# A change to a kernel

A Trainium2 kernel in Tile. Each change is traced through the code before it is run; then its result is given, and at the end why.

## The inputs

From the reference program:

~~~python
kernel_name = 'mk_decoder_postln_d1_seqx_r4_461b4e'
~~~

The reference program's inputs, by name, type and shape:

~~~text
x: float32 [8, 256, 256]
ctx_1024: float32 [8, 256, 256]
L0_attn_diff: float32 [4, 256, 256]
L0_attn_h_in_proj_w: float32 [1024, 256]
L0_attn_h_conv_w: float32 [512, 4]
L0_attn_h_conv_b: float32 [512]
L0_attn_h_x_proj_w: float32 [48, 512]
L0_attn_h_dt_proj_w: float32 [512, 16]
L0_attn_h_dt_proj_b: float32 [512]
L0_attn_h_A_log: float32 [512, 16]
L0_attn_h_D_param: float32 [512]
L0_attn_h_out_proj_w: float32 [256, 512]
L0_attn_d_in_proj_w: float32 [1024, 256]
L0_attn_d_conv_w: float32 [512, 4]
L0_attn_d_conv_b: float32 [512]
L0_attn_d_x_proj_w: float32 [48, 512]
L0_attn_d_dt_proj_w: float32 [512, 16]
L0_attn_d_dt_proj_b: float32 [512]
L0_attn_d_A_log: float32 [512, 16]
L0_attn_d_D_param: float32 [512]
L0_attn_d_out_proj_w: float32 [256, 512]
L0_xattn_Wq: float32 [256, 256]
L0_xattn_bq: float32 [256]
L0_xattn_Wk: float32 [256, 256]
L0_xattn_bk: float32 [256]
L0_xattn_Wv: float32 [256, 256]
L0_xattn_bv: float32 [256]
L0_xattn_Wo: float32 [256, 256]
L0_xattn_bo: float32 [256]
L0_xattn_W1: float32 [256, 1024]
L0_xattn_b1: float32 [1024]
L0_xattn_W2: float32 [1024, 256]
L0_xattn_b2: float32 [256]
L0_xattn_ln1_g: float32 [256]
L0_xattn_ln1_b: float32 [256]
L0_xattn_ln2_g: float32 [256]
L0_xattn_ln2_b: float32 [256]
L0_ffn_router_w: float32 [160, 256]
L0_ffn_expert_bias: float32 [160]
L0_ffn_w_gate: float32 [160, 128, 256]
L0_ffn_w_down: float32 [160, 256, 128]
L0_ffn_w_gate_shared: float32 [128, 256]
L0_ffn_w_down_shared: float32 [256, 128]
~~~

## The kernel

This version passes the check below. Parts that the changes do not touch are left out, as marked.

~~~python
from contextlib import ExitStack
import concourse.bass as bass
import concourse.tile as tile
from concourse import mybir
from concourse.bass_types import dram_disjoint_views
from concourse.masks import make_identity
from concourse._compat import with_exitstack
F32 = mybir.dt.float32
AF = mybir.ActivationFunctionType
ALU = mybir.AluOpType
AX = mybir.AxisListType
P = 128
B, S, D = 8, 256, 256
KD = D // P
TT = S // P
DI = 512
KI = DI // P
NS = 16
RK = 16
NTAP = 4
FF = 1024
KF = FF // P
NE = 160
TOPK = 8
ROUTED_SCALE = 2.5
EPS = 1e-5
NR = 4
NG = NS // NR
CH = P // NR
NC = DI // CH
NP = NC // 2
PAIRS = 4
LEAD = 3
NT = 512
T = B * S
NTT = T // P
FIRST_ROWS = 5
FIRST = 56
LANES = 8
MOST = -(-(T * TOPK // P + NE) // LANES) * LANES
FEW = 32
PER = P // FEW
SHARED = 18
USUAL = T * TOPK // P + 2 * LANES - FIRST
CAP = 1600
OVER = -(-(T * TOPK // P + T * TOPK // CAP) // LANES) * LANES
FILLS = 16
W = D + 2
BIG = 1 << 20
C_CONVW = 0
C_CONVB = C_CONVW + KI * NTAP
C_DTB = C_CONVB + KI
C_D = C_DTB + KI
C_ALOG = C_D + KI
C_BQ = C_ALOG + NC * NG
C_BK = C_BQ + KD
# ... lines 57 to 59 left out
C_BV = C_H1 + KD
C_END = C_BV + KD
R_BO, R_B2, R_G1, R_H1, R_G2, R_H2 = (i * D for i in range(6))
R_EB = 6 * D
R_END = R_EB + NE
@with_exitstack
def decoder_layer(
    ctx: ExitStack,
    tc: tile.TileContext,
    x: bass.AP,
# ... lines 70 to 85 left out
):
    nc = tc.nc
    PSUM = bass.MemoryType.PSUM
    I32 = mybir.dt.int32
    keep = ctx.enter_context(tc.tile_pool(name="keep", bufs=1))
    pools = {}
    small = ctx.enter_context(tc.tile_pool(name="small", bufs=4))
    dram = ctx.enter_context(tc.tile_pool(name="dram", bufs=1, space=bass.MemoryType.DRAM))
    ident = keep.tile([P, P], F32, name="ident")
    make_identity(nc, ident)
    eps = keep.tile([P, 1], F32, name="eps")
    nc.vector.memset(eps, EPS)
    x3_d = dram.tile([T, D], F32, name="x3_d")
    x3t_d = dram.tile([P, KD, B * S], F32, name="x3t_d")
    y_d = dram.tile([T * TOPK, D], F32, name="y_d")
    pairs_d = dram.tile([NE * CAP, W], F32, name="pairs_d")
    over_d = dram.tile([NE * (T - CAP), W], F32, name="over_d")
    info_d = dram.tile([P, NTT, TOPK, 2], F32, name="info_d")
    pair_views = dram_disjoint_views(pairs_d, NTT * TOPK + 1)
    over_views = dram_disjoint_views(over_d, NTT * TOPK)
    y_views = dram_disjoint_views(y_d, FIRST + MOST + OVER + SHARED)
    so_far = keep.tile([P, NE], F32, name="so_far")
    nc.gpsimd.iota(so_far, pattern=[[T // P, NE]], base=0, channel_multiplier=0, allow_small_or_imprecise_dtypes=True)
    tiny = keep.tile([P, 1], F32, name="tiny")
    nc.vector.memset(tiny, 1e-9 / ROUTED_SCALE)
    expert_no = keep.tile([P, NE], F32, name="expert_no")
    nc.gpsimd.iota(expert_no, pattern=[[1, NE]], base=0, channel_multiplier=0, allow_small_or_imprecise_dtypes=True)
    part_no = keep.tile([P, 1], F32, name="part_no")
    nc.gpsimd.iota(part_no, pattern=[[0, 1]], base=0, channel_multiplier=1, allow_small_or_imprecise_dtypes=True)
    few_no = keep.tile([P, 1], F32, name="few_no")
    for q in range(PER):
        nc.vector.tensor_scalar_add(few_no[q * FEW : (q + 1) * FEW], part_no[q * FEW : (q + 1) * FEW], float(-q * FEW))
    minus_one = keep.tile([P, 1], F32, name="minus_one")
    nc.vector.memset(minus_one, -1.0)
    turn = keep.tile([P, 2, -(-MOST // P)], I32, name="turn")
    nc.gpsimd.iota(turn, pattern=[[0, 2], [P, turn.shape[-1]]], base=0, channel_multiplier=1)
    nc.vector.tensor_single_scalar(turn[:, 0, :], turn[:, 0, :], LANES - 1, op=ALU.bitwise_and)
    nc.vector.tensor_single_scalar(turn[:, 1, :], turn[:, 1, :], LANES.bit_length() - 1, op=ALU.logical_shift_right)
    lane_step = keep.tile([P, 2, turn.shape[-1]], F32, name="lane_step")
    nc.vector.tensor_copy(lane_step, turn)
    ones = keep.tile([P, P], F32, name="ones")
    nc.vector.memset(ones, 1.0)
    before_me = keep.tile([P, P], F32, name="before_me")
    nc.gpsimd.affine_select(
        out=before_me, in_=ones, pattern=[[1, P]], compare_op=ALU.is_gt, fill=0.0, base=0, channel_multiplier=-1
    )
    def bank(name):
        return pools["ps"].tile([P, NT], F32, tag="ps", name=name)
    in_act = [""]
    def tables(name):
        if in_act[0] != name:
            nc.scalar.preload_act_table_set(name)
        in_act[0] = name
    def exps():
        tables("natural_log_exp_and_others")
    silus = "silu_and_others"
    def moments(src, name):
        n = src.shape[1]
        st = small.tile([P, n, 6], F32, tag="st", name=f"st_{name}")
        mv = small.tile([P, n, 2], F32, tag="mv", name=f"mv_{name}")
        for c in range(n):
            nc.vector.bn_stats(st[:, c, :], src[:, c, :])
        for c in range(n):
            nc.vector.bn_aggr(mv[:, c, :], st[:, c, :])
        return mv
    def normed(dst, src, mv, name):
        n = src.shape[1]
        rs = small.tile([P, n], F32, tag="rs", name=f"rs_{name}")
        nm = small.tile([P, n], F32, tag="nm", name=f"nm_{name}")
        nb = small.tile([P, n], F32, tag="nb", name=f"nb_{name}")
        exps()
        nc.scalar.activation(rs, mv[:, :, 1], AF.Ln, bias=eps)
        nc.scalar.activation(rs, rs, AF.Exp, scale=-0.5)
        nc.scalar.activation(nm, mv[:, :, 0], AF.Identity, scale=-1.0)
        for c in range(n):
            nc.scalar.activation(nb[:, c : c + 1], nm[:, c : c + 1], AF.Identity, scale=rs[:, c : c + 1])
        for c in range(n):
            nc.scalar.activation(
                dst[:, c, :], src[:, c, :], AF.Identity, bias=nb[:, c : c + 1], scale=rs[:, c : c + 1]
            )
    def layernorm(dst, src, name):
        normed(dst, src, moments(src, name), name)
    def turned(src, name):
        pt = bank(f"pt_{name}").rearrange("p (k t) -> p k t", k=KD)
        for k in range(KD):
            for c in range(TT):
                nc.tensor.transpose(pt[:, k, c * P : (c + 1) * P], src[:, c, k * P : (k + 1) * P], ident)
        return pt
    def mid(row, n):
        return row[:, None, :].to_broadcast([P, n, row.shape[-1]])
    lst = ctx.enter_context(tc.tile_pool(name="lst", bufs=1))
    with ExitStack() as first:
        wts = first.enter_context(tc.tile_pool(name="wts", bufs=1))
        scan = ctx.enter_context(ExitStack())
        m1 = scan.enter_context(tc.tile_pool(name="m1", bufs=1, side="right"))
        m2 = scan.enter_context(tc.tile_pool(name="m2", bufs=2, side="right"))
        m4 = scan.enter_context(tc.tile_pool(name="m4", bufs=PAIRS, side="right"))
        m5 = scan.enter_context(tc.tile_pool(name="m5", bufs=5, side="right"))
        pools["ps"] = first.enter_context(tc.tile_pool(name="ps_rest", bufs=2, space=PSUM))
        ps_head = scan.enter_context(tc.tile_pool(name="ps_head", bufs=1, space=PSUM, side="right"))
        held = scan.enter_context(tc.tile_pool(name="held", bufs=1, space=PSUM, side="right"))
        a1 = first.enter_context(tc.tile_pool(name="a1", bufs=1))
        a2 = first.enter_context(tc.tile_pool(name="a2", bufs=2))
        dr = first.enter_context(tc.tile_pool(name="dr", bufs=2, space=bass.MemoryType.DRAM))
        def weight(src, k, n, name):
            t = wts.tile([P, k, n], F32, name=name)
            nc.sync.dma_start(t, src.rearrange("(k p) n -> p k n", p=P))
            return t
        xt = wts.tile([P, KD, S], F32, name="xt")
        def load_x(b):
            nc.sync.dma_start(xt, x_t[:, b, :].rearrange("(k p) t -> p k t", p=P))
        cv = wts.tile([P, C_END], F32, name="cv")
        nc.sync.dma_start(cv, cols)
        load_x(0)
        in_x = weight(in_w[0], KD, DI, "in_x")
        in_z = weight(in_w[1], KD, DI, "in_z")
        xp_sb = weight(xp_w, KI, RK + 2 * NS, "xp_sb")
        dt_sb = wts.tile([RK, DI], F32, name="dt_sb")
        nc.sync.dma_start(dt_sb, dt_w)
        out_sb = weight(out_w, KI, D, "out_sb")
        rv = wts.tile([P, R_END], F32, name="rv")
        nc.sync.dma_start(rv, rows.partition_broadcast(P))
        wq, wk, wv, wo = (weight(attn_w[i], KD, D, f"attn_w{i}") for i in range(4))
        w1_sb = weight(w1, KD, FF, "w1_sb")
        w2_sb = weight(w2, KF, D, "w2_sb")
        rt_sb = weight(router, KD, NE, "rt_sb")
        no_pair = a1.tile([P, TOPK, W], F32, tag="rows8_1", name="no_pair")[:, 0, :]
        nc.vector.memset(no_pair, 0.0)
        nc.vector.memset(no_pair[:, D : D + 1].bitcast(I32), BIG)
        nc.scalar.dma_start(y_d[0:1, 0:1], no_pair[0:1, 0:1])
        def fill(i):
            n = NE // FILLS
            v = pairs_d.rearrange("(e p) w -> p e w", e=NE)[:P, i * n : (i + 1) * n, :]
            nc.scalar.dma_start(v, no_pair[:, None, :].to_broadcast([P, n, W]))
        na = wts.tile([P, NC * NG], F32, name="na")
        exps()
# ... lines 222 to 224 left out
        diag = wts.tile([P, KI, P], F32, name="diag")
        for k in range(KI):
            nc.vector.tensor_scalar_mul(diag[:, k, :], ident, cv[:, C_D + k : C_D + k + 1])
        over = wts.tile([P, CH], F32, name="over")
        nc.vector.tensor_add(over, ident[:, :CH], ident[:, CH : 2 * CH])
        for r in range(2, NR):
            nc.vector.tensor_add(over, over, ident[:, r * CH : (r + 1) * CH])
        decay = [held.tile([P, NG // 2, S], F32, name=f"decay{j}") for j in range(2)]
        for t in decay:
            nc.vector.memset(t[:, :, 0:1], 0.0)
        states = held.tile([P, NG, S], F32, name="states")
        states_f = states.rearrange("p g t -> p (g t)")
        ya = held.tile([P, 2, S], F32, name="ya")
        def head(b, made):
            t = made["t"] = {}
            def bank(name):
                return ps_head.tile([P, NT], F32, tag="ps_head", name=name)
# ... lines 242 to 284 left out
        def projected(bank, b, w, j, name):
            pj = bank(f"{name}_{b}_{j}").rearrange("p (e t) -> p e t", e=2)
            for e in range(2):
                o = (2 * j + e) * P
                for k in range(KD):
                    nc.tensor.matmul(pj[:, e, :], w[:, k, o : o + P], xt[:, k, :], start=(k == 0), stop=(k == KD - 1))
            return pj
        def tap_now(b, j, t):
            if j == 0:
                t["u"] = m2.tile([P, KI, S], F32, tag="u", name=f"u_{b}")
            for e in range(2):
                k = 2 * j + e
                nc.scalar.activation(
                    t["u"][:, k, :], t["pj", j][:, e, :], AF.Identity, bias=cv[:, C_CONVB + k : C_CONVB + k + 1],
                    scale=cv[:, C_CONVW + (k + 1) * NTAP - 1 : C_CONVW + (k + 1) * NTAP],
                )
        def taps_before(b, j, e, t):
            k, u = 2 * j + e, t["u"]
            for i in range(NTAP - 1):
                late = NTAP - 1 - i
                nc.vector.scalar_tensor_tensor(
                    u[:, k, late:], t["pj", j][:, e, : S - late],
                    cv[:, C_CONVW + k * NTAP + i : C_CONVW + k * NTAP + i + 1], u[:, k, late:], ALU.mult, ALU.add,
                )
        def gate_part(b, j, pz, t):
            if j == 0:
                t["sz"] = m2.tile([P, KI, S], F32, tag="sz", name=f"sz_{b}")
            nc.scalar.copy(t["sz"][:, 2 * j : 2 * j + 2, :], pz)
        def steps_b_c(bank, b, t):
            px = bank(f"px_{b}")
            for k in range(KI):
                nc.tensor.matmul(
                    px[: RK + 2 * NS, :S], xp_sb[:, k, :], t["u"][:, k, :], start=(k == 0), stop=(k == KI - 1)
                )
            return px
        def b_c(b, t, made):
            t["xd"] = m1.tile([RK + 2 * NS, S], F32, tag="xd", name=f"xd_{b}")
            nc.scalar.copy(t["xd"], t["px"][: RK + 2 * NS, :S])
            bc_d = dr.tile([2, NS, S], F32, tag="bc_d", name=f"bc_d_{b}")
            nc.sync.dma_start(bc_d.rearrange("a n t -> (a n) t"), t["xd"][RK:, :])
            made["bc"] = [m2.tile([P, NG, S], F32, tag=f"bc{a}", name=f"bc{a}_{b}") for a in range(2)]
            made["bc_d"] = bc_d
            for n in ("v", "e", "delta"):
                t[n] = m1.tile([P, KI, S], F32, tag=n, name=f"{n}_{b}")
            t["spread_d"] = dr.tile([2, DI, S], F32, tag="spread_d", name=f"spread_d_{b}")
        def wider(bank, b, j, t):
            pd = bank(f"pd_{b}_{j}").rearrange("p (e t) -> p e t", e=2)
            for i in range(2):
                k = 2 * j + i
                nc.tensor.matmul(pd[:, i, :], dt_sb[:, k * P : (k + 1) * P], t["xd"][:RK, :], start=True, stop=True)
            return pd
        def with_bias(b, k, pd, t):
            nc.scalar.activation(t["v"][:, k, :], pd, AF.Identity, bias=cv[:, C_DTB + k : C_DTB + k + 1])
        def exp_of(part, t):
            nc.scalar.activation(t["e"][:, part], t["e"][:, part], AF.Exp, scale=-1.0)
            nc.scalar.activation(t["delta"][:, part], t["e"][:, part], AF.Identity, bias=ones[:, 0:1])
        def rounding(part, t):
            e = t["e"][:, part]
            nc.vector.scalar_tensor_tensor(e, t["delta"][:, part], 1.0, e, ALU.subtract, ALU.subtract)
        def log_of(part, t):
            tables("natural_log")
            nc.scalar.activation(t["delta"][:, part], t["delta"][:, part], AF.Ln)
            exps()
        def step_sizes(part, t):
            delta = t["delta"][:, part]
            nc.vector.scalar_tensor_tensor(delta, t["v"][:, part], 0.0, delta, ALU.max, ALU.add)
        def spread_out(b, part, t, made, eng):
            eng.tensor_mul(t["v"][:, part], t["delta"][:, part], t["u"][:, part])
            for a, n in enumerate(("delta", "v")):
                d = t["spread_d"][a].rearrange("(k p) t -> p k t", p=P)
                nc.sync.dma_start(d[:, part], t[n][:, part])
            made.setdefault("spread", [])
            made.update(u=t["u"], spread_d=t["spread_d"], spread_to=part.stop)
            if "sz" in t:
                made["sz"] = t["sz"]
        def warm(n):
            for _ in range(n):
                nc.tensor.matmul(states[:, 0, :P], ident, ones, start=True, stop=True)
        def first_head(made):
            t = made["t"] = {}
# ... lines 365 to 392 left out
        def first_gate(made):
            t = made["t"]
            for j in range(KI // 2):
                yield 1 + 3 * j, 1
                pz = projected(bank, 0, in_z, j, "pz")
                yield 3 + 3 * j, 0
                gate_part(0, j, pz, t)
            load_x(1)
            tables(silus)
            nc.scalar.activation(t["sz"], t["sz"], AF.Silu)
            exps()
            made["sz"] = t["sz"]
        def rows_of(b, a, made):
            for r in range(NR):
                nc.sync.dma_start(
                    made["bc"][a][r * CH : (r + 1) * CH],
                    made["bc_d"][a].rearrange("(g r) t -> r g t", r=NR)[r].partition_broadcast(CH),
                )
        def spread(b, j, made):
            both = []
            for a, name in enumerate(("spread_delta", "spread_du")):
                t = m4.tile([P, 2, S], F32, tag=name, name=f"{name}_{b}_{j}")
                for r in range(NR):
                    nc.sync.dma_start(
                        t[r * CH : (r + 1) * CH],
                        made["spread_d"][a, 2 * j * CH : 2 * (j + 1) * CH, :].rearrange("(q i) t -> i q t", i=CH),
                    )
                both.append(t)
            made["spread"].append(both)
        def product(b, n, made):
            g = m4.tile([P, NG, S], F32, tag="g", name=f"g_{b}_{n}")
            nc.gpsimd.tensor_mul(g, made["bc"][0], mid(made["spread"][n // 2][1][:, n % 2, :], NG))
            made[n] = g.rearrange("p g t -> p (g t)")
        def decays(b, n, made, j):
            delta = made["spread"][n // 2][0]
            for e in range(NG // 2):
                g = j * (NG // 2) + e
                nc.scalar.activation(
                    decay[j][:, e, 1:], delta[:, n % 2, 1:], AF.Exp,
                    scale=na[:, n * NG + g : n * NG + g + 1],
                )
        def scans(b, n, made, j):
            part = slice(j * NT, (j + 1) * NT)
            nc.vector.tensor_tensor_scan(
                states_f[:, part], decay[j].rearrange("p g t -> p (g t)"), made[n][:, part], 0.0,
                ALU.mult, ALU.add,
            )
        def read_out(b, n, made):
            h = m5.tile([P, NG, S], F32, tag="h", name=f"h_{b}_{n}")
            nc.vector.tensor_mul(h, states, made["bc"][1])
            made["h", n] = h
        def summed(b, k, made):
            nc.tensor.matmul(
                ya[:, k % 2, :], diag[:, k, :], made["u"][:, k, :], start=True, stop=False, skip_group_check=True
            )
            hs = [made.pop(("h", k * NR + q)) for q in range(NR)]
            for g in range(NG):
                for q in range(NR):
                    nc.tensor.matmul(
                        ya[q * CH : (q + 1) * CH, k % 2, :], over, hs[q][:, g, :],
                        start=False, stop=(g == NG - 1), skip_group_check=True, tile_position=(0, q * CH),
                    )
        def gated(k, made):
            nc.vector.tensor_mul(made["sz"][:, k, :], made["sz"][:, k, :], ya[:, k % 2, :])
        def fetched(b):
            xn = a2.tile([P, TT, D], F32, tag="xn", name=f"xn_{b}")
            nc.sync.dma_start(xn, x[b].rearrange("(c p) d -> p c d", p=P))
            ct = a1.tile([P, KD, S], F32, tag="ct", name=f"ct_{b}")
            nc.sync.dma_start(ct, cx_t[:, b, :].rearrange("(k p) t -> p k t", p=P))
            cn = a2.tile([P, TT, D], F32, tag="cn", name=f"cn_{b}")
            nc.sync.dma_start(cn, cx[b].rearrange("(c p) d -> p c d", p=P))
            return xn, ct, cn
        def rest(b, sz, xn, ct, cn):
            def projected(w, src, name):
                pp = bank(f"p{name}_{b}").rearrange("p (m t) -> p m t", m=KD)
                for m in range(KD):
                    for k in range(KD):
                        nc.tensor.matmul(
                            pp[:, m, :], w[:, k, m * P : (m + 1) * P], src[:, k, :], start=(k == 0), stop=(k == KD - 1)
                        )
                return pp
            def biased(dst, pp, bias):
                for m in range(KD):
                    nc.scalar.activation(dst[:, m, :], pp[:, m, :], AF.Identity, bias=cv[:, bias + m : bias + m + 1])
                return dst
# ... lines 478 to 494 left out
            early = a1.tile([P, 4, KD, S], F32, tag="early", name=f"early_{b}")
# ... lines 496 to 512 left out
            x1t = a1.tile([P, KD, S], F32, tag="x1t", name=f"x1t_{b}")
# ... lines 514 to 530 left out
            top = small.tile([P, TT], F32, tag="top", name=f"top_{b}")
# ... lines 532 to 534 left out
            total = small.tile([P, TT], F32, tag="total", name=f"total_{b}")
# ... lines 536 to 556 left out
            at = a1.tile([P, KD, S], F32, tag="x1t", name=f"at_{b}")
# ... lines 558 to 576 left out
            x2t = a1.tile([P, KD, S], F32, tag="x2t", name=f"x2t_{b}")
# ... lines 578 to 585 left out
            ht = a1.tile([P, KF, S], F32, tag="ht", name=f"ht_{b}")
# ... lines 587 to 621 left out
            x3 = a1.tile([P, TT, D], F32, tag="x2t", name=f"x3_{b}")
            normed(x3, x2, mv, f"x3_{b}")
            nc.sync.dma_start(x3_d[b * S : (b + 1) * S, :].rearrange("(c p) d -> p c d", p=P), x3)
            rows8 = [a1.tile([P, TOPK, W], F32, tag=f"rows8_{c}", name=f"rows8_{b}_{c}") for c in range(TT)]
# ... lines 626 to 630 left out
            xt = a1.tile([P, KD, S], F32, tag="x3t", name=f"x3t_{b}")
# ... lines 632 to 642 left out
            pr = a1.tile([P, TT, NE], F32, tag="pr", name=f"pr_{b}")
# ... lines 644 to 647 left out
            chosen = a1.tile([P, TT, NE], F32, tag="chosen", name=f"chosen_{b}")
            best = small.tile([P, TT, TOPK], F32, tag="best", name=f"best_{b}")
            which = small.tile([P, TT, TOPK], mybir.dt.uint32, tag="which", name=f"which_{b}")
            whichf = small.tile([P, TT, TOPK], F32, tag="whichf", name=f"whichf_{b}")
            den = small.tile([P, TT], F32, tag="den", name=f"den_{b}")
# ... lines 653 to 677 left out
            info = small.tile([P, TT, TOPK, 2], F32, tag="info", name=f"info_{b}")
            place = small.tile([P, TT, TOPK], F32, tag="place", name=f"place_{b}")
            placei = small.tile([P, TT, TOPK], I32, tag="placei", name=f"placei_{b}")
            expert = a1.tile([P, TT, TOPK], I32, tag="expert", name=f"expert_{b}")
            late = a1.tile([P, TT, TOPK], F32, tag="late", name=f"late_{b}")
            for c in range(TT):
                at = pn[:, c * NE : (c + 1) * NE]
                key = a1.tile([P, NE], F32, tag="key", name=f"key_{b}_{c}")
# ... lines 686 to 696 left out
            for c in range(TT):
                yield 90 + c, 0
                match = a1.tile([P, TOPK, TOPK], F32, tag="match", name=f"match_{b}_{c}")
# ... lines 700 to 704 left out
                share = small.tile([P, TOPK], F32, tag="share", name=f"share_{b}_{c}")
# ... lines 706 to 710 left out
        def scatter(b, placei, rows8):
            for c in range(TT):
                for j in range(TOPK):
                    nc.gpsimd.indirect_dma_start(
                        out=pair_views[(b * TT + c) * TOPK + j],
                        out_offset=bass.IndirectOffsetOnAxis(ap=placei[:, c, j : j + 1], axis=0),
                        in_=rows8[c][:, j, :], in_offset=None, bounds_check=NE * CAP - 1, oob_is_err=False,
                    )
                    if j % 2:
                        yield
        def go(stages):
            while stages:
                try:
                    return next(stages[0])
                except StopIteration:
                    stages.pop(0)
        lists = {}
        def places(kinds):
            p = 0
            for kind in kinds:
                p += (2, 3, 1)[kind]
                yield p, kind
        def rooms(tmp, wide):
            used = {}
            def room(tag, n):
                if tag == "de":
                    return wide
                if tag not in used:
                    used[tag] = sum(w for _, w in used.values()), n
                assert used[tag][0] + n <= tmp.shape[1]
                return tmp[:, used[tag][0] : used[tag][0] + n]
            return room
        def counted(name, cnt):
            yield 1
            total = bank(f"total_{name}")[:, :NE]
            nc.tensor.matmul(total, ones, so_far, start=True, stop=True)
            yield 0
            nc.vector.scalar_tensor_tensor(cnt, expert_no, float(-T), total, ALU.mult, ALU.add)
        def whole_blocks(nblk, cnti):
            nc.vector.tensor_scalar_add(nblk, nblk, float(P - 1))
            nc.vector.tensor_copy(cnti, nblk)
            nc.vector.tensor_single_scalar(cnti, cnti, P.bit_length() - 1, op=ALU.logical_shift_right)
            nc.vector.tensor_copy(nblk, cnti)
        def added_up(ends, nblk):
            nc.vector.tensor_tensor_scan(ends, ones[:, 0:1].to_broadcast([P, NE]), nblk, 0.0, ALU.mult, ALU.add)
        def lane_of(name, kept, ends):
            leni = kept.tile([P, 1], I32, name=f"leni_{name}")
            length = kept.tile([P, 1], F32, name=f"len_{name}")
            nc.vector.tensor_scalar_add(length, ends[:, NE - 1 : NE], float(LANES - 1))
            nc.vector.tensor_copy(leni, length)
            nc.vector.tensor_single_scalar(leni, leni, LANES.bit_length() - 1, op=ALU.logical_shift_right)
            nc.vector.tensor_copy(length, leni)
            lists["len", name] = length, leni
        def listed(name, q, n, kept, room, ends, nblk, done=None, cnt=None, pitch=CAP):
            length = lists["len", name][0]
            step = lane_step[:, 1, q : q + 1]
            bn = kept.tile([P, 1], F32, name=f"bn_{name}_{q}")
            past = kept.tile([P, 1], F32, name=f"past_{name}_{q}")
# ... lines 769 to 771 left out
            val = kept.tile([P, 3], F32, name=f"val_{name}_{q}")
            of, start, again = (val[:, i : i + 1] for i in range(3))
            pre, at, end = (kept.tile([P, 1], F32, name=f"{x}_{name}_{q}") for x in ("pre", "at", "end"))
# ... lines 775 to 806 left out
            where = kept.tile([P, 2, n], I32, name=f"where_{name}_{q}")
            skip = kept.tile([P, n], I32, name=f"skip_{name}_{q}")
            of_row = kept.tile([P, n], F32, name=f"of_row_{name}_{q}") if n == P else room("of_row", n)
# ... lines 810 to 824 left out
        def listed_few(kept, room, ends, whole, cnt):
            n = SHARED * PER
            val = kept.tile([P, 3], F32, name="val_few")
            of, start, again = (val[:, i : i + 1] for i in range(3))
            at, end = (kept.tile([P, 1], F32, name=f"{x}_few") for x in ("at", "end"))
# ... lines 830 to 846 left out
            where = kept.tile([P, 2, n], I32, name="where_few")
            skip = kept.tile([P, SHARED], I32, name="skip_few")
# ... lines 849 to 853 left out
        def first_list():
            assert not scattered
            come = lst.tile([1, 2], F32, name="come")
            nc.sync.dma_start(come[:, 0:1], pairs_d[0:1, 0:1])
            room = rooms(
                *(m1.tile([P, KI, S], F32, tag=x, name=f"room_{x}").rearrange("p k t -> p (k t)") for x in "ve")
            )
            cnt, nblk, ends = (room(x, NE) for x in ("cnt", "nblk", "ends"))
            done = lists["done"] = lst.tile([P, NE], F32, name="done")
# ... lines 863 to 880 left out
        def other_list(kept):
            room = rooms(*(kept.tile([P, 3 * P], F32, name=f"room_b{i}") for i in range(2)))
            cnt, nblk, ends = (kept.tile([P, NE], F32, name=f"{x}_b") for x in ("cnt", "nblk", "ends"))
            left, whole, few, few_ends, some = (
                kept.tile([P, NE], F32, name=f"{x}_b") for x in ("left", "whole", "few", "few_ends", "some")
            )
            lefti = kept.tile([P, NE], I32, name="lefti_b")
            done, cnti = lists["done"], room("cnti", NE).bitcast(I32)
            over = lists["over"] = kept.tile([P, NE], F32, name="over")
            resti = lists["rest"] = kept.tile([P, 1], I32, name="resti")
            lists["b"] = kept, room, ends, nblk, done, cnt
            def kinds():
# ... lines 893 to 918 left out
                rest_of, most_over = (kept.tile([P, 1], F32, name=x) for x in ("rest_of", "most_over"))
# ... lines 920 to 926 left out
        def begin(stages):
            c = [now + 1, stages, None]
            chains.append(c)
            c[2] = next(stages)
        def go_on(places=1):
            nonlocal now
            for _ in range(places):
                now += 1
                while True:
                    due = [c for c in chains if c[0] + c[2][0] <= now]
                    if not due:
                        break
                    c = min(due, key=lambda c: c[2][1])
                    c[2] = next(c[1], None)
                    if c[2] is None:
                        chains.remove(c)
        E_ = mybir.EngineType
        with tc.manual_schedule(engines={E_.PE, E_.Activation, E_.DVE, E_.Pool}):
            starting = first_head(rows_made[0])
            next(starting)
            def with_values():
                pb = bank("pb")
                for k in range(KD):
                    bv = a1.tile([P, P], F32, tag="key", name=f"bv_{k}")
                    nc.vector.tensor_scalar_mul(bv, ones, cv[:, C_BV + k : C_BV + k + 1])
                    nc.tensor.matmul(pb[:, :D], bv, wo[:, k, :], start=(k == 0), stop=(k == KD - 1))
                nc.vector.tensor_add(rv[:, R_BO : R_BO + D], rv[:, R_BO : R_BO + D], pb[:, :D])
# ... lines 954 to 957 left out
            def load(upto):
                nonlocal loaded
                while loaded < min(upto, B * NP):
                    b, j = loaded // NP, loaded % NP
                    if 2 * (j + 1) > NR * rows_made[b].get("spread_to", 0):
                        break
                    if j == 0:
                        rows_of(b, 0, rows_made[b])
                    spread(b, j, rows_made[b])
                    if j == 0:
                        rows_of(b, 1, rows_made[b])
                    loaded += 1
# ... lines 970 to 1028 left out
            NX = LANES
            bw = ctx.enter_context(tc.tile_pool(name="bw", bufs=1, side="right"))
            bx = ctx.enter_context(tc.tile_pool(name="bx", bufs=3, side="right"))
            bo = ctx.enter_context(tc.tile_pool(name="bo", bufs=6, side="right"))
            bp = ctx.enter_context(tc.tile_pool(name="bp", bufs=2, space=PSUM, side="right"))
            NXX = NX + 2
            we = [bw.tile([P, KD * P + D], F32, name=f"we{i}") for i in range(NX)]
            xg = [bw.tile([P, W], F32, name=f"xg{i}") for i in range(NXX)]
# ... lines 1037 to 1039 left out
            tail = lists["tail"] = ctx.enter_context(tc.tile_pool(name="tail", bufs=1, side="right"))
            base = lists["base"] = tail.tile([P, NTT, D], F32, name="base")
            x3t = lists["x3t"] = tail.tile([P, KD, B * S], F32, name="x3t")
            def load_x3(rows):
                tiles = slice(rows.start * TT, rows.stop * TT)
                cols = slice(rows.start * S, rows.stop * S)
                nc.sync.dma_start(base[:, tiles], x3_d[cols, :].rearrange("(i p) d -> p i d", p=P))
                nc.sync.dma_start(x3t[:, :, cols], x3t_d[:, :, cols])
            sh = bw.tile([P, KD * P + D], F32, name="sh")
            nc.sync.dma_start(sh, shared)
            under = {}
            loads = {}
            def fetch(turn):
                kind, i = turn
                why = "a number past the last expert or place makes the DMA skip"
                def numbers(where, v, i, n, engine, most):
                    _, at = nc.values_load_multi_w_load_instructions(
                        where[0:1, v, i : i + n], engines=[engine], min_val=0, max_val=most,
                        skip_runtime_bounds_check_because=why,
                    )
                    if most >= NE:
                        return at
                    return [nc.s_assert_within(a, 0, most, skip_runtime_bounds_check_because=why) for a in at]
                def load_w(w, e):
                    src = experts[bass.ds(e, 1), :, :].rearrange("o p n -> p (o n)")
                    nc.sync.dma_start(w, src, bounds_check="skip_entire_dma")
                if kind == "few":
                    where, skip = lists["few"]
# ... lines 1068 to 1070 left out
                    x = shared_x[n % len(shared_x)]
                    at = numbers(where, 0, i * PER, PER, E_.SP, NE - 1)
                    for q in range(PER):
                        load_w(w[q], at[q])
                    at = numbers(where, 1, i * PER, PER, E_.Activation, NE * CAP - FEW)
                    for q in range(PER):
                        nc.scalar.dma_start(
# ... lines 1078 to 1085 left out
                w, x = we[n % NX], xg[n % NXX]
                src = {"a": pair_views[NTT * TOPK], "b": pairs_d, "c": over_d}[kind]
                if i % 2 == 0:
                    lists["at"] = (
                        numbers(where, 0, i, 2, E_.SP, NE - 1), numbers(where, 1, i, 2, E_.Activation, src.shape[0] - P)
                    )
                load_w(w, lists["at"][0][i % 2])
                nc.scalar.dma_start(x, src[bass.ds(lists["at"][1][i % 2], P), :], bounds_check="skip_entire_dma")
                under[turn] = dict(w=[w], x=x, skip=skip[:, i : i + 1])
            def turn_x(turn):
                t = under[turn]
                name = f"{turn[0]}_{turn[1]}"
                pt = bp.tile([P, NT], F32, tag="bt", name=f"bt_{name}")[:, : KD * P]
                for k in range(KD):
                    nc.tensor.transpose(pt[:, k * P : (k + 1) * P], t["x"][:, k * P : (k + 1) * P], ident)
                t["xt"] = bx.tile([P, KD * P], F32, tag="bx", name=f"bx_{name}")
                nc.vector.tensor_copy(t["xt"], pt)
                t["pair"] = bo.tile([P, 1], I32, tag="pair", name=f"pair_{name}")
                nc.vector.tensor_tensor(t["pair"], t["x"][:, D : D + 1].bitcast(I32), t["skip"], ALU.add)
            def inner(turn):
                t = under[turn]
                name = f"{turn[0]}_{turn[1]}"
                ph = bp.tile([P, NT], F32, tag="bh", name=f"bh_{name}")[:, :P]
                n = P // len(t["w"])
                for q, w in enumerate(t["w"]):
                    for k in range(KD):
                        nc.tensor.matmul(
                            ph[:, q * n : (q + 1) * n], w[:, k * P : (k + 1) * P],
                            t["xt"][:, k * P + q * n : k * P + (q + 1) * n], start=(k == 0), stop=(k == KD - 1),
                        )
                t["g"] = bx.tile([P, P], F32, tag="bg", name=f"bg_{name}")
                tables(silus)
                nc.scalar.activation(t["g"], ph, AF.Silu)
            def outer(turn, odd):
                t = under[turn]
                name = f"{turn[0]}_{turn[1]}"
                py = bp.tile([P, NT], F32, tag="by", name=f"by_{name}")[:, :D]
                if len(t["w"]) == 1:
                    nc.tensor.matmul(py, t["g"], t["w"][0][:, KD * P :], start=True, stop=True)
                else:
                    for q, w in enumerate(t["w"]):
                        part = slice(q * FEW, (q + 1) * FEW)
                        nc.tensor.matmul(
                            py[part], t["g"][:, part], w[:, KD * P :], start=True, stop=True, skip_group_check=True,
                            tile_position=(0, q * FEW),
                        )
                t["y"] = bo.tile([P, D], F32, tag="bo", name=f"bo_{name}")
# ... lines 1133 to 1137 left out
            def store(turn):
                t = under.pop(turn)
                nc.gpsimd.indirect_dma_start(
                    out=y_views[turn[1] + {"a": 0, "b": FIRST, "c": FIRST + MOST, "few": FIRST + MOST + OVER}[turn[0]]],
                    out_offset=bass.IndirectOffsetOnAxis(ap=t["pair"], axis=0),
                    in_=t["y"], in_offset=None, bounds_check=T * TOPK - 1, oob_is_err=False,
                )
            def go_through(turns, between):
                n = len(turns)
                fetched = 0
                for s in range(-2, n + 1):
                    while fetched < min(n, max(s, 0) + NX - 1):
                        fetch(turns[fetched])
                        fetched += 1
                    if 0 <= s + 2 < n:
                        turn_x(turns[s + 2])
                    if 0 <= s + 1 < n:
                        inner(turns[s + 1])
                    if 0 <= s < n:
                        outer(turns[s], s % 2)
                    if 0 <= s - 1 < n:
                        store(turns[s - 1])
                    between(s)
            def sums(b):
                if b % 2 == 0:
                    ph = bank(f"sh_{b}")
                    for k in range(KD):
                        nc.tensor.matmul(
                            ph, sh[:, k * P : (k + 1) * P], lists["x3t"][:, k, b * S : b * S + NT],
                            start=(k == 0), stop=(k == KD - 1),
                        )
                    yield
                    lists["hs"] = lists["tail"].tile([P, NT], F32, tag=f"hs{b // 2 % 2}", name=f"hs_{b}")
                    nc.scalar.activation(lists["hs"], ph, AF.Silu)
                    yield
                pn = bank(f"yn_{b}").rearrange("p (c d) -> p c d", c=TT)
                for c in range(TT):
                    i = (b % 2) * TT + c
                    nc.tensor.matmul(
                        pn[:, c, :], lists["hs"][:, i * P : (i + 1) * P], sh[:, KD * P :], start=True, stop=True
                    )
                yield
                part = lists["base"][:, b * TT : (b + 1) * TT, :]
                nc.vector.tensor_add(part, part, pn)
                yield
            def rest_of_chains():
                while now < routed:
                    go_on()
                    go(scattered)
                    yield
                begin(other_list(bw))
                while chains or scattered:
                    go_on()
                    go(scattered)
                    yield
            def rows_summed():
                for b in range(B):
                    yield from sums(b)
            beside = [rest_of_chains(), rows_summed()]
            LINKS, THEN, MANY = 4.4, 1.6, 14
            gone = 0
            def between(s):
# ... lines 1200 to 1202 left out
                if s < 0:
                    return
                if s < FIRST - NX:
                    while gone < LINKS * min(s + 1, MANY) + THEN * max(s + 1 - MANY, 0):
                        next(beside[0], None)
                        gone += 1
                elif s == FIRST - NX:
# ... lines 1210 to 1212 left out
                    pools["ps"] = ctx.enter_context(tc.tile_pool(name="ps", bufs=2, space=PSUM))
                    late = ctx.enter_context(tc.tile_pool(name="late", bufs=1))
                    shared_w.extend(late.tile([P, KD * P + D], F32, name=f"shared_w{i}") for i in range(3 * PER))
                    shared_x.extend(late.tile([P, W], F32, name=f"shared_x{i}") for i in range(3))
                    for t in shared_x:
                        nc.gpsimd.memset(t, 0.0)
                elif s == FIRST + LANES:
                    load_x3(slice(B - 2, B))
                elif s > FIRST:
                    next(beside[1], None)
            turns = [("a", i) for i in range(FIRST)]
            few = 0
            for i in range(USUAL):
                turns.append(("b", i))
                if few < SHARED and (i + 1) * SHARED >= (few + 1) * (USUAL - 4):
                    turns.append(("few", few))
                    few += 1
            go_through(turns, between)
    y8s = ctx.enter_context(tc.tile_pool(name="y8s", bufs=5))
    def summed_up():
        on, pn = {}, {}
        for i in range(NTT + 1):
            if i < NTT:
                y8 = y8s.tile([P, TOPK, D], F32, tag="y8", name=f"y8_{i}")
                nc.sync.dma_start(
                    y8, y_d[i * P * TOPK : (i + 1) * P * TOPK, :].rearrange("(p j) d -> p j d", j=TOPK)
                )
                half = TOPK // 2
                nc.vector.tensor_add(y8[:, :half, :], y8[:, :half, :], y8[:, half:, :])
                pn[i] = bank(f"on_{i}")[:, :D]
                for j in range(half):
                    nc.tensor.matmul(pn[i], ident, y8[:, j, :], start=(j == 0), stop=(j == half - 1))
            if i > 0:
                k = i - 1
                t = y8s.tile([P, 1, D], F32, tag="on", name=f"on_{k}")
                nc.vector.tensor_add(t[:, 0, :], pn.pop(k), lists["base"][:, k, :])
                normed(t, t, moments(t, f"on_{k}"), f"on_{k}")
                nc.scalar.dma_start(out.rearrange("b s d -> (b s) d")[k * P : (k + 1) * P, :], t[:, 0, :])
    with tc.manual_schedule(engines={E_.PE, E_.Activation, E_.DVE, E_.Pool}):
        summed_up()
    more = nc.values_load(lists["rest"][0:1, 0:1], min_val=1, max_val=MOST + T)
    in_act[0] = ""
    with tc.If(more > 1):
        with (
            tc.tile_pool(name="rest8", bufs=1) as rest8,
            tc.manual_schedule(engines={E_.PE, E_.Activation, E_.DVE, E_.Pool}),
        ):
            for q in range(-(-USUAL // P), -(-MOST // P)):
                for _ in listed("b", q, P, *lists["b"]):
                    pass
            go_through([("b", i) for i in range(USUAL, MOST)], lambda s: None)
            no_pair = rest8.tile([P, W], F32, name="no_pair_c")
            nc.vector.memset(no_pair, 0.0)
            nc.vector.memset(no_pair[:, D : D + 1].bitcast(I32), BIG)
            nc.sync.dma_start(
                over_d.rearrange("(e p) w -> p e w", e=NE)[:P], no_pair[:, None, :].to_broadcast([P, NE, W])
            )
            info = rest8.tile([P, NTT, TOPK, 2], F32, name="info_c")
            nc.sync.dma_start(info, info_d)
            for i in range(NTT):
                r8 = rest8.tile([P, TOPK, W], F32, tag="r8", name=f"r8_{i}")
                nc.sync.dma_start(r8[:, :, :D], x3_d[i * P : (i + 1) * P, None, :].to_broadcast([P, TOPK, D]))
                nc.gpsimd.iota(
                    r8[:, :, D : D + 1].bitcast(I32), pattern=[[1, TOPK], [0, 1]], base=i * P * TOPK,
                    channel_multiplier=TOPK,
                )
                nc.vector.tensor_copy(r8[:, :, D + 1], info[:, i, :, 1])
                placei, ei = (rest8.tile([P, TOPK], I32, tag=x, name=f"{x}_c{i}") for x in ("placei", "ei"))
                e, late = (rest8.tile([P, TOPK], F32, tag=x, name=f"{x}_c{i}") for x in ("e", "late"))
# ... lines 1282 to 1285 left out
                nc.vector.scalar_tensor_tensor(place, e, float(-T), place, ALU.mult, ALU.add)
                nc.vector.tensor_scalar_add(place, place, float(-CAP))
                nc.vector.tensor_scalar(late, place, 0.0, float(BIG), ALU.is_lt, ALU.mult)
                nc.vector.tensor_add(place, place, late)
                nc.vector.scalar_tensor_tensor(placei, e, float(T - CAP), place, ALU.mult, ALU.add)
                for j in range(TOPK):
                    nc.gpsimd.indirect_dma_start(
                        out=over_views[i * TOPK + j], out_offset=bass.IndirectOffsetOnAxis(ap=placei[:, j : j + 1], axis=0),
                        in_=r8[:, j, :], in_offset=None, bounds_check=NE * (T - CAP) - 1, oob_is_err=False,
                    )
            kept, room, ends, nblk = lists["b"][:4]
# ... lines 1297 to 1301 left out
            for q in range(-(-OVER // P)):
                for _ in listed("c", q, P, rest8, room, ends, nblk, cnt=over, pitch=T - CAP):
                    pass
            go_through([("c", i) for i in range(OVER)], lambda s: None)
            summed_up()
def laid_out(inputs):
    import numpy as np
    def get(name):
        return np.asarray(inputs[name])
    def columns(v, width=1):
        return v.reshape(-1, P, width).transpose(1, 0, 2).reshape(P, -1)
# ... lines 1313 to 1353 left out
def kernel(**inputs):
# ... lines 1355 to 1358 left out
    for name, a in laid_out(inputs).items():
        arrays[f"in_{name}_dram"] = a
        args.append(
            nc.dram_tensor(f"in_{name}_dram", a.shape, mybir.dt.from_np(a.dtype), kind="ExternalInput").ap()
        )
    args.append(nc.dram_tensor("out_0_dram", (B, S, D), F32, kind="ExternalOutput").ap())
    with tile.TileContext(nc) as tc:
        decoder_layer(tc, *args)
    r = run_bass_kernel_spmd(nc, [arrays], core_ids=[0])
    return r.results[0]["out_0_dram"]
~~~

## The check

Each version is built for the chip and then run in the instruction-level simulator with its race detector on. The run must end, and the outputs must be finite and agree with the reference within bounds. A version can fail by a data race, a semaphore race, a deadlock, NaN or inf, wrong values, a read of memory that it has not written, or a refusal by the build. The simulator fills memory that was never written with NaN and refuses most reads of bytes that still belong to an earlier tile. Tile gives a tile its slot at its first write; tiles of one tag take their slots in the order in which the code first writes them, while other ready work may be reordered; a deadlock over slots is found when the kernel is built.

## Change 1, to the kernel above

~~~diff
--- before.py
+++ after.py
@@ -40,9 +40,9 @@
 MOST = -(-(T * TOPK // P + NE) // LANES) * LANES
 FEW = 32
 PER = P // FEW
-SHARED = 18
-USUAL = T * TOPK // P + 2 * LANES - FIRST
-CAP = 1600
+SHARED = 6
+USUAL = 64
+CAP = 512
 OVER = -(-(T * TOPK // P + T * TOPK // CAP) // LANES) * LANES
 FILLS = 16
 W = D + 2
~~~

### Trace

1. The diff has one hunk of three constants.
   - `SHARED` 18→6 touches `n = SHARED * PER` (72→24), `skip_few`, the count of `y_views`, and the few turns.
   - `USUAL` 88→64 touches the b turns, the spacing of few turns, the first `q` of the rest lists and the start of the rest loop.
   - `CAP` 1600→512 touches `pairs_d` (256000→81920 rows), `over_d` (71680→245760 rows), `OVER` (144→160), bounds checks and `pitch`.

2. Shapes. `fill` rearranges `pairs_d` with p = CAP = 512 and takes `[:P]`, which is legal. `over_d` uses p = 1536, also legal. Total DRAM rows stay 160·2048. The `y_views` count becomes 56+288+160+6 = 510, and the largest index is 56+288+160+5 = 509, so the store index stays inside.

3. Do the sentinels still leave the range? `BIG` is 1048576. In the over path a negative place is at least -512, so the sum is at least 1048064, beyond 245759. The row numbers stay below 2^24, which is exact in fp32. `oob_is_err=False` closes this.

4. Turn loop. The condition is `(i + 1) * SHARED >= (few + 1) * (USUAL - 4)`, that is 6(i+1) ≥ 60(few+1). Few turns are added at i = 9, 19, 29, 39, 49 and 59: all six. The list has 56+64+6 = 126 turns. The first few turn is number 66, fetched at s = 60, after `shared_w` and `shared_x` are made at s = 48.

5. Does `between` still drain `rows_summed`? Each even `b` yields 4 times and each odd one 2, so 24 in all. The steps s = 57..126 without 64 give 69 calls, which is enough. `load_x3(slice(B - 2, B))` at s = 64 precedes b = 6.

6. Lanes. The rest loop starts at i = 64, a multiple of `LANES` and even, so `i % 2 == 0` refreshes `lists["at"]` on its first fetch. The rest lists use q from ceil(64/128) = 1 to 2, and q = 0 already covers b blocks 64..127. The weight slot is `n % NX`; the line that forms n is left out.

7. First list. With 1600 no expert could pass CAP in 5·256 = 1280 tokens; with 512 one could. Whether `first_list` clips its counts is in left-out lines, so nothing is concluded from it.

8. Capacity: do the unconditional turns still cover every pair? There are T·TOPK = 16384 pairs. A full-width turn stores at most 128 rows, and a few turn PER·FEW = 128 rows. Before, the turns could store (56+88+18)·128 = 20736 rows. Now they can store (56+64+6)·128 = 126·128 = 16128 rows. That is 256 short of 16384 whatever the routing and however well the blocks fill.

9. Who else writes `y_d` before it is read? The printed writes are `nc.scalar.dma_start(y_d[0:1, 0:1], no_pair[0:1, 0:1])`, one element, and the `store` scatter. No printed line fills `y_d`. So after `go_through(turns, between)` at least 255 rows are still unwritten, even counting the one-element row as written.

10. What reads them? `summed_up()` stands in its own `manual_schedule` before `with tc.If(more > 1):`, so it runs unconditionally. Its `nc.sync.dma_start(y8, y_d[...])` loads every row, i = 0..15. Those missing rows arrive as NaN by the simulator's fill. `tensor_add` folds the halves of `y8`, the matmul with `ident` spreads NaN over its column within the block (0·NaN is NaN), and `normed` passes it on to `out`.

11. Does the If close this? Inside it, b turns 64..287 and c turns 0..159 run, then `summed_up()` again, overwriting `out`. The final output may therefore become finite if `more` is right; the lines that set `resti` are left out. The first pass has nevertheless already read unwritten rows and computed on NaN. Tile's ordering of DRAM writes to `out` does not remove that.

12. Remaining places. `listed("c", ...)` runs two trips, ceil(160/128) = 2, the same as for 144, so the `rest8` tile set does not grow by trip count. `where_few` shrinks. No new operand or engine appears, and every `y_views` index is used once per turn.

13. Weighing. The shortage of 256 rows is certain on every schedule, and the unconditional `summed_up` meets it before the fallback can write them. The possible overrun in the first list is only data-dependent and unseen. The forecast is NaN on the way, met in the first `summed_up`; a pass would need the simulator to tolerate these transient values and the fallback to repair all of `out`.

Verdict before the run: it produces NaN or inf (chance of passing: 27 in 100).

### Result

The version produced NaN or inf.

~~~text
NonfiniteError: y_d_72 has 23552 nan elements, 8.984375%
~~~

## Trying a fix

Steps 8 to 10 found this fault: `y_d_72` is `y_d`, and 23552 elements are 92 rows of 256, 8.984375% of one 1024-row load in `summed_up`. A repair must make every row finite before the unconditional pass; a fill does so for any routing and keeps all three constants.

~~~diff
--- before.py
+++ after.py
@@ -213,5 +213,7 @@
         nc.vector.memset(no_pair, 0.0)
         nc.vector.memset(no_pair[:, D : D + 1].bitcast(I32), BIG)
-        nc.scalar.dma_start(y_d[0:1, 0:1], no_pair[0:1, 0:1])
+        nc.scalar.dma_start(
+            y_d.rearrange("(n p) d -> p n d", p=P), no_pair[:, None, :D].to_broadcast([P, T * TOPK // P, D])
+        )
         def fill(i):
             n = NE // FILLS
~~~

Columns 0 to 255 of `no_pair` are zero, so all 16384 rows of `y_d` become finite before any `store`, and the first pass only gives a provisional `out`. The fill has 16384 runs, 1024 per engine if sixteen share it. The risk moves to the `tc.If` body, which must now run, store the missing pairs and rewrite `out`; its left-out list lines may hide a second fault. Printed indices and bounds there fit, so a pass is more likely than not. Chance of passing: 66 in 100.

The patched version passed the check.

The pass confirms that the early read now finds defined data and that `out` ends right; the patched version was not run on a chip. The patch mostly quiets the check: the first `summed_up()` still adds up without the missing pairs. "A repair must make every row finite" is too strong: more turns, at the price of a constant and only where no expert passes `CAP`, or keeping the first pass off when `more > 1`, if the left-out lines set `resti` rightly, would likely also serve. The forecast's worry over the `tc.If` body rested on left-out lines.

## Why change 1 failed

The rule that decides is the simulator's: it fills memory that was never written with NaN, and here the read of the unwritten rows of `y_d` met it. The capacity comes from the code. Before the change, 56 + 88 + 18 = 162 turns had room for 20736 rows, above the 16384 of `T * TOPK`.

On a chip the first pass would likely compute on stale DRAM and be overwritten by the second, so the harm is likely only to the check; the lines that set `resti` are left out.

The trace in hindsight. The forecast was right. Steps 8 to 10 decided it, and their counts hold. The message names `y_d` itself, so the run likely ended at the load, before the `tensor_add`, matmul and `normed` of step 10 and the computing on NaN of step 11. The 256 of step 8 is a floor for the whole of `y_d`; partly filled blocks likely add to it, and so may pairs past the smaller `CAP`.

Step 6 left the line forming `n` open, and steps 7 and 11 rested on left-out lines. The patched version keeps `CAP` and the turn counts, so its pass settles, for these inputs and in the simulator only, step 11's doubt whether the fallback repairs `out`. It also shows that step 7's clipping question did no harm there, though not whether any expert passed `CAP`.

To carry over. When a change cuts the unconditional work and leaves the remainder to a conditional fallback, count the rows the unconditional part can store against those read before the fallback, and check what initialises the difference.
